# A change to a kernel

A Trainium2 kernel in Tile for eight cores. Each change is traced through the code before it is run; then its result is given, and at the end why.

## The inputs

From the reference program:

~~~python
kernel_name = 'mk_flamingo_gated_d1_seqx_r8_5dbd93'
~~~

The reference program's inputs, by name, type and shape, before any split over the cores:

~~~text
x: bfloat16 [8, 128, 256]
ctx_2048: bfloat16 [8, 128, 256]
g_xattn: bfloat16 [1]
g_ffn: bfloat16 [1]
L0_xattn_ssm_kernel: bfloat16 [16, 256]
L0_xattn_D: bfloat16 [16]
L0_ffn_w_norm: bfloat16 [256]
L0_ffn_w_router: bfloat16 [256, 32]
L0_ffn_w_gate: bfloat16 [32, 256, 176]
L0_ffn_w_up: bfloat16 [32, 256, 176]
L0_ffn_w_down: bfloat16 [32, 176, 256]
L0_ffn_sw_gate: bfloat16 [256, 704]
L0_ffn_sw_up: bfloat16 [256, 704]
L0_ffn_sw_down: bfloat16 [704, 256]
L0_ffn_w_shared_gate: bfloat16 [256, 1]
~~~

## The kernel

This version passes the check below.

~~~python
import numpy as np
import ml_dtypes
import concourse.bass as bass
from concourse import mybir
from concourse.libnrt import (
    PhysicalAddress,
    get_dma_mask_from_physical,
    logical_to_physical_core_id,
)
ACT = mybir.ActivationFunctionType
ALU = mybir.AluOpType
BF = mybir.dt.bfloat16
F32 = mybir.dt.float32
ALL8 = ("core_a", "core_b", "hbm")
NCORE = 8
P = 128
FR = mybir.dt.float32r
POOL = mybir.EngineType.Pool
SP = mybir.EngineType.SP
ACTE = mybir.EngineType.Activation
GROUP4 = ("core_b", "hbm")
def input_shard_spec():
    return {
        "x": (None, ALL8, None),
        "ctx_2048": (None, ALL8, None),
        "L0_xattn_ssm_kernel": (ALL8, None),
        "L0_xattn_D": (ALL8,),
        "L0_ffn_w_gate": (GROUP4, None, None),
        "L0_ffn_w_up": (GROUP4, None, None),
        "L0_ffn_w_down": (GROUP4, None, None),
    }
def _order_tables():
    b = np.arange(P) // 16
    r = np.arange(P) % 16
    before_b = b[:, None] < b[None, :]
    same_b = b[:, None] == b[None, :]
    before_r = r[:, None] < r[None, :]
    t = np.stack([before_b | (same_b & before_r), before_b | same_b, before_b], axis=1)
    return t.astype(np.float32).astype(ml_dtypes.bfloat16)
def kernel(tc, ins, outs):
    nc = tc.nc
    order_t = nc.inline_tensor(_order_tables(), name="order_tab")
    with (
        tc.sbuf_pool(name="sb", bufs=1) as sb,
        tc.psum_pool(name="ps", bufs=1) as ps,
        tc.tile_pool(name="dr", bufs=1, space=bass.MemoryType.DRAM) as dr,
    ):
        _body(tc, nc, ins, outs[0], sb, ps, order_t, dr)
def _arms(tc, engines):
    for arm in tc.SwitchCoreId(engines, n=128):
        chip = arm.logical - arm.logical % NCORE
        yield arm, arm.logical % NCORE, chip
def _to(arm, chip, rank):
    dst = logical_to_physical_core_id(chip + rank, arm.node_id_4)
    pa = PhysicalAddress.from_phys(dst)
    return pa, get_dma_mask_from_physical(arm.pa.phys, dst)
def _body(tc, nc, ins, out, sb, ps, order_t, dr):
    def S(shape, dt, name):
        return sb.tile(shape, dt, name=name)
    def bank(shape, dt=F32):
        return ps.tile(shape, dt, tag="bank", bufs=6, name="bank")
    def acc(shape, dt=F32):
        return ps.tile(shape, dt, tag="acc", bufs=2, name="acc")
    xin = S([P, 3, 2, P], BF, "xin")
    gm_all = S([P, NCORE, 64], BF, "gm_all")
    part_in = S([P, 3, 256], BF, "part_in")
    fin_dr = dr.tile([8, P, 256], BF, name="fin_dr")
    with tc.collective(
        replica_groups=[list(range(NCORE))],
        shared_outs=[xin[:], gm_all[:], part_in[:], fin_dr[:]],
        sems=6,
    ) as cc, tc.manual_schedule():
        _compute(tc, nc, ins, out, S, bank, acc, order_t, cc, xin, gm_all, part_in, fin_dr)
def _compute(tc, nc, ins, out, S, bank, acc, order_t, cc, xin, gm_all, part_in, fin_dr):
    s_x, s_g, s_f, s_f1, *s_p = cc.sems
    ksb = S([1, 2, P], BF, "ksb")
    d_sb = S([1, 2], BF, "d_sb")
    kpad = S([1, 256, 2], F32, "kpad")
    ctx_sb = S([P, 256], BF, "ctx_sb")
    x_sb = S([P, 256], BF, "x_sb")
    ta_bf = S([P, 2, P], BF, "ta_bf")
    ta = S([P, 2, P], FR, "ta")
    tb = S([P, P, 2], F32, "tb")
    ident = S([P, P], BF, "ident")
    ident32 = S([P, P], F32, "ident32")
    flip = S([P, P], BF, "flip")
    mhalf = S([P, 1], F32, "mhalf")
    warm = S([P, 512], BF, "warm")
    gts = S([P, 2], BF, "gts")
    tg = S([P, 2], F32, "tg")
    wn = S([P, 2], BF, "wn")
    wn32 = S([P, 2], F32, "wn32")
    wr = S([P, 2, 32], BF, "wr")
    wsg = S([P, 2, 1], BF, "wsg")
    rw = S([P, 2, 34], FR, "rw")
    order_sb = S([P, 3, P], BF, "order_sb")
    swg = S([P, 2, 704], BF, "swg")
    swu = S([P, 2, 704], BF, "swu")
    swd = S([P, 6, 256], BF, "swd")
    wg = S([P, 2, 8 * 176], BF, "wg")
    wu = S([P, 2, 8 * 176], BF, "wu")
    wd = S([P, 11, 256], BF, "wd")
    xT = S([P, 2, P], BF, "xT")
    xTr = S([P, 2, P], FR, "xTr")
    gm = S([P, 64], BF, "gm")
    part_out = S([P, 3, 256], BF, "part_out")
    fin = S([P, 256], BF, "fin")
    ksrc = ins["L0_xattn_ssm_kernel"]
    nc.sync.dma_start(out=ksb[:], in_=ksrc[:, 0:P].rearrange("(o h) l -> o h l", o=1))
    nc.scalar.dma_start(out=d_sb[:], in_=ins["L0_xattn_D"][:].rearrange("(o h) -> o h", o=1))
    nc.sync.dma_start(out=x_sb[:], in_=ins["x"][:, :, :].rearrange("b r l -> (b r) l"))
    nc.scalar.dma_start(out=ctx_sb[:], in_=ins["ctx_2048"][:, :, :].rearrange("b r l -> (b r) l"))
    wsrc = [
        (w[:].rearrange("p k (e f) -> p k e f", f=176)[:, k], ins[n][:, :, :].rearrange("e (p k) f -> p k e f", k=2)[:, k])
        for w, n in ((wg, "L0_ffn_w_gate"), (wu, "L0_ffn_w_up"))
        for k in range(2)
    ]
    k_ap = ksrc[:, :]
    nc.sync.dma_start(
        out=ta_bf[:], in_=bass.AP(k_ap.tensor, k_ap.offset + 1, [[1, P], [256, 2], [1, P]])
    )
    nc.sync.dma_start(out=wsrc[0][0][:, 0:4], in_=wsrc[0][1][:, 0:4])
    dum = S([1, 2], F32, "dum")
    nc.vector.memset(warm[:], 0.0)
    nc.vector.memset(dum[:], 0.0)
    nc.scalar.activation(dum[:, 0:1], dum[:, 1:2], ACT.Silu)
    nc.vector.memset(kpad[:, 0:P], 0.0)
    pid = nc.vector.partition_id()
    e0 = 8 * (pid % 4)
    nc.gpsimd.memset(ident32[:], 0.0)
    nc.gpsimd.affine_select(
        out=ident32[:], in_=ident32[:], compare_op=ALU.not_equal, fill=1.0, base=0,
        pattern=[[-1, P]], channel_multiplier=1,
    )
    nc.gpsimd.tensor_copy(ident[:], ident32[:])
    nc.gpsimd.memset(flip[:], 0.0)
    nc.gpsimd.affine_select(
        out=flip[:], in_=flip[:], compare_op=ALU.not_equal, fill=1.0, base=1 - P,
        pattern=[[1, P]], channel_multiplier=1,
    )
    nc.gpsimd.memset(mhalf[:], -0.5)
    def warm_up(n):
        wp = bank([P, 512])
        for _ in range(n):
            nc.tensor.matmul(wp[:], lhsT=warm[:, 0:P], rhs=warm[:], start=True, stop=True)
    def rsqrt(v, eps, nm):
        r = S([P, 1], F32, nm + "r")
        if eps is None:
            nc.gpsimd.tensor_tensor(r[:], v, mhalf[:], ALU.pow)
            return r
        t = S([P, 1], F32, nm + "t")
        nc.vector.tensor_scalar(t[:], v, eps, None, ALU.add)
        nc.gpsimd.tensor_tensor(r[:], t[:], mhalf[:], ALU.pow)
        return r
    nc.vector.tensor_copy(kpad[:, P:256].rearrange("o l h -> o h l"), ksb[:])
    nc.vector.tensor_add(kpad[:, P], ksb[:, :, 0], d_sb[:])
    w_at = []
    for d in range(4):
        reg = nc.vector.alloc_register(f"core{d}")
        if d:
            nc.vector.reg_alu(reg, pid, d, ALU.bitwise_xor)
        else:
            nc.vector.reg_mov(reg, pid)
        at = []
        for mul, add, top_val in ((8, 0, 56), (64, e0, 472)):
            r = nc.vector.alloc_register(f"at{d}_{mul}")
            nc.vector.reg_mul(r, reg, mul)
            if mul == 64:
                nc.vector.reg_add(r, r, add)
            at.append(nc.vector.snap(r, donate=True, min_val=0, max_val=top_val))
        w_at.append(at)
    p_ap = kpad[:]
    nc.sync.dma_start(
        out=tb[:].rearrange("m l h -> m (l h)"), in_=bass.AP(p_ap.tensor, p_ap.offset + 2 * P, [list(p_ap.ap[0]), [-2, P], [1, 2 * P]])
    )
    for i, n in enumerate(("g_xattn", "g_ffn")):
        nc.sync.dma_start(out=gts[:, i : i + 1], in_=ins[n][:].partition_broadcast(P))
    nc.sync.dma_start(out=wsrc[0][0][:, 4:8], in_=wsrc[0][1][:, 4:8])
    nc.sync.dma_start(out=wsrc[1][0], in_=wsrc[1][1])
    nc.sync.dma_start(out=wn[:], in_=ins["L0_ffn_w_norm"][:].rearrange("(p k) -> p k", k=2))
    nc.sync.dma_start(out=wr[:], in_=ins["L0_ffn_w_router"][:, :].rearrange("(p k) e -> p k e", k=2))
    nc.sync.dma_start(out=wsg[:], in_=ins["L0_ffn_w_shared_gate"][:, :].rearrange("(p k) e -> p k e", k=2))
    nc.sync.dma_start(out=wsrc[2][0], in_=wsrc[2][1])
    nc.sync.dma_start(out=wsrc[3][0], in_=wsrc[3][1])
    nc.sync.dma_start(out=order_sb[:], in_=order_t[:, :, :])
    mvq = S([P, 2], F32, "mvq")
    stq = S([P, 6], F32, "stq")
    nc.vector.bn_stats(stq[:], x_sb[:])
    nc.vector.bn_aggr(mvq[:], stq[:])
    rq = rsqrt(mvq[:, 1:2], 1e-5, "q")
    q_sb = S([P, 256], FR, "q_sb")
    nc.vector.tensor_scalar(q_sb[:], x_sb[:], mvq[:, 0:1], None, ALU.subtract)
    warm_up(7)
    kT = S([P, 2, P], BF, "kT")
    ktp = bank([P, 2, P], BF)
    for mc in range(2):
        nc.tensor.transpose(ktp[:, mc], ctx_sb[:, mc * P : (mc + 1) * P], ident[:])
    tap = bank([P, 2, P])
    nc.tensor.matmul(tap[:], lhsT=flip[:], rhs=ta_bf[:], start=True, stop=True)
    nc.vector.tensor_copy(kT[:], ktp[:])
    nc.scalar.copy(ta[:], tap[:])
    diagq = S([P, P], FR, "diagq")
    nc.scalar.activation(diagq[:], ident32[:], ACT.Copy, scale=rq[:])
    warm_up(3)
    kv = S([P, 2, 2, 512], FR, "kv")
    def products(eng, mc, h):
        kk = kT[:, mc].rearrange("p (b h i) -> p h b i", b=8, h=2)[:, h]
        eng.tensor_tensor(
            kv[:, mc, h].rearrange("p (b i j) -> p b i j", b=8, i=8),
            kk.unsqueeze(3).broadcast_to([P, 8, 8, 8]),
            kk.unsqueeze(2).broadcast_to([P, 8, 8, 8]),
            ALU.mult,
        )
    products(nc.vector, 0, 0)
    products(nc.gpsimd, 1, 0)
    products(nc.vector, 0, 1)
    products(nc.gpsimd, 1, 1)
    qtp = bank([P, 2, P])
    for lc in range(2):
        nc.tensor.matmul(qtp[:, lc], lhsT=q_sb[:, lc * P : (lc + 1) * P], rhs=diagq[:], start=True, stop=True)
    qT = S([P, 2, P], F32, "qT")
    nc.scalar.copy(qT[:], qtp[:])
    tbr = tb[:].bitcast(FR)
    z = S([P, 2, 8, P], FR, "z")
    identg = S([P, P], FR, "identg")
    xa = [acc([P, P]), acc([P, P])]
    cut = {(0, 0): (0, 8), (0, 1): (0, 4, 8), (1, 0): (0, 8), (1, 1): (0, 6, 8)}
    yps = {k: [bank([P, 8, j - i, 8]) for i, j in zip(c, c[1:])] for k, c in cut.items()}
    def conv(lc, h, mc):
        w = ta[:, h] if lc > mc else tbr[:, :, h]
        c = cut[lc, h]
        for y, i, j in reversed(list(zip(yps[lc, h], c, c[1:]))):
            rhs = kv[:, mc, h].rearrange("p (b ij) -> p b ij", b=8)[:, :, 8 * i : 8 * j]
            nc.tensor.matmul(y[:], lhsT=w, rhs=rhs, start=(mc == 0), stop=(mc == lc))
    def times_q(eng, lc, h, i0, i1):
        c = cut[lc, h]
        n = max(n for n in range(len(c) - 1) if c[n] <= i0)
        y = yps[lc, h][n][:, :, i0 - c[n] : i1 - c[n]]
        if eng is nc.gpsimd:
            y_sb = S([P, 8, i1 - i0, 8], F32, f"y{lc}{h}{i0}")
            nc.scalar.copy(y_sb[:], y)
            y = y_sb[:]
        eng.tensor_mul(
            z[:, lc].rearrange("p i (b h j) -> p h b i j", b=8, h=2)[:, h, :, i0:i1],
            y,
            qT[:, lc].rearrange("p (b h i) -> p h b i", b=8, h=2)[:, h, :, i0:i1]
            .unsqueeze(3).broadcast_to([P, 8, i1 - i0, 8]),
        )
    x1 = S([P, 2, P], F32, "x1")
    st1 = S([P, 2, 6], F32, "st1")
    mv1 = S([P, 2], F32, "mv1")
    def sum_i(lc, i0, i1):
        for i in range(i0, i1):
            nc.tensor.matmul(xa[lc][:], lhsT=z[:, lc, i], rhs=identg[:], start=False, stop=(i == 7))
    conv(0, 0, 0)
    conv(1, 0, 0)
    conv(0, 1, 0)
    conv(1, 0, 1)
    for lc in range(2):
        nc.tensor.matmul(
            xa[lc][:], lhsT=ident[:], rhs=x_sb[:, lc * P : (lc + 1) * P], start=True, stop=False
        )
    nc.scalar.activation(tg[:], gts[:], ACT.Tanh)
    nc.scalar.activation(identg[:], ident32[:], ACT.Copy, scale=tg[:, 0:1])
    times_q(nc.vector, 0, 0, 0, 4)
    times_q(nc.vector, 0, 1, 0, 4)
    times_q(nc.vector, 0, 0, 4, 8)
    times_q(nc.gpsimd, 0, 1, 4, 8)
    conv(1, 1, 0)
    conv(1, 1, 1)
    times_q(nc.gpsimd, 1, 1, 6, 8)
    sum_i(0, 0, 8)
    nc.gpsimd.tensor_copy(wn32[:], wn[:])
    nc.gpsimd.tensor_copy(rw[:, :, 0:32], wr[:])
    nc.gpsimd.tensor_copy(rw[:, :, 32:33], wsg[:])
    nc.gpsimd.tensor_copy(rw[:, :, 33:34], wsg[:])
    times_q(nc.vector, 1, 0, 0, 4)
    times_q(nc.vector, 1, 1, 0, 4)
    times_q(nc.vector, 1, 0, 4, 8)
    times_q(nc.vector, 1, 1, 4, 6)
    sum_i(1, 0, 8)
    nc.vector.bn_stats(st1[:, 0], xa[0][:])
    eps1 = 1e-11 / (1.0 + 1e-6)
    nc.vector.tensor_scalar(st1[:, 0, 2:3], st1[:, 0, 2:3], 256.0 * eps1, None, ALU.add)
    nc.scalar.copy(x1[:, 0], xa[0][:])
    nc.vector.bn_stats(st1[:, 1], xa[1][:])
    nc.vector.bn_aggr(mv1[:], st1[:])
    rs = rsqrt(mv1[:, 1:2], None, "s")
    x1f = x1[:].rearrange("p a l -> p (a l)")
    xc = S([P, 256], FR, "xc")
    diag = S([P, P], FR, "diag")
    for lc in range(2):
        nc.vector.tensor_scalar(xc[:, lc * P : (lc + 1) * P], xa[lc][:], mv1[:, 0:1], None, ALU.subtract)
    nc.scalar.copy(x1[:, 1], xa[1][:])
    nc.vector.tensor_scalar(diag[:], ident32[:], rs[:], (1.0 + 1e-6) ** -0.5, ALU.mult, ALU.mult)
    warm_up(6)
    for k in range(2):
        xnp = bank([P, P])
        nc.tensor.matmul(xnp[:], lhsT=xc[:, k::2], rhs=diag[:], start=True, stop=True)
        if k == 0:
            nc.scalar.activation(xT[:, k], xnp[:], ACT.Copy, scale=wn32[:, k : k + 1])
            xnp0 = xnp
        else:
            nc.vector.tensor_scalar(xT[:, k], xnp[:], wn32[:, k : k + 1], None, ALU.mult)
            nc.vector.tensor_scalar(xTr[:, 0], xnp0[:], wn32[:, 0:1], None, ALU.mult)
            nc.scalar.activation(xTr[:, k], xnp[:], ACT.Copy, scale=wn32[:, k : k + 1])
    for arm, me, chip in _arms(tc, [POOL]):
        for d in (1, 2, 3):
            pa, mask = _to(arm, chip, me ^ d)
            cc.remote_dma(
                xin[:, d - 1], xT[:], remote_sem=s_x, pid=pa.pnc, routing_id=pa.rid, dma_engine_mask=mask
            )
    cc.wait_inc(s_x, 48, acquire=[xin[:]])
    r1 = rsqrt(mv1[:, 1:2], 1e-5 - eps1, "r1")
    r1t = S([P, 1], F32, "r1t")
    nc.gpsimd.tensor_mul(r1t[:], r1[:], tg[:, 1:2])
    base = S([P, 256], F32, "base")
    nc.gpsimd.tensor_scalar(base[:], x1f, mv1[:, 0:1], r1t[:], ALU.subtract, ALU.mult)
    nc.gpsimd.tensor_add(base[:], base[:], x1f)
    h_own = S([P, 11, P], BF, "h_own")
    hs_own = S([P, 11, P], BF, "hs_own")
    hs = S([P, 11, 384], BF, "hs")
    h1 = S([P, 11, 384], BF, "h1")
    hw_own = S([P, 11, P], BF, "hw_own")
    hw = S([P, 11, 384], BF, "hw")
    wbc = S([P, 4, P], BF, "wbc")
    def own_mm(w, s0, s1):
        dst = bank([P, s1 - s0, P])
        for s in range(s0, s1):
            for k in range(2):
                nc.tensor.matmul(
                    dst[:, s - s0], lhsT=w[:, k, s::11], rhs=xT[:, k], start=(k == 0), stop=(k == 1)
                )
        return dst
    cuts = ((0, 4), (4, 8), (8, 11))
    own_g = [own_mm(wg, 0, 4)]
    lg = acc([P, 34])
    for k in range(2):
        nc.tensor.matmul(lg[:], lhsT=xTr[:, k], rhs=rw[:, k], start=(k == 0), stop=(k == 1))
    own_g += [own_mm(wg, *c) for c in cuts[1:]]
    own_u = [own_mm(wu, *c) for c in cuts]
    top = S([P, 8], F32, "top")
    nc.vector.max(top[:], lg[:, 0:32])
    nq = S([P, 1], F32, "nq")
    nc.vector.tensor_scalar(nq[:], top[:, 0:1], -0.25, None, ALU.mult)
    th = S([P, 32], F32, "th")
    nc.scalar.activation(th[:], lg[:, 0:32], ACT.Tanh, bias=nq[:], scale=0.25)
    ths = S([P, 1], F32, "ths")
    nc.scalar.activation(ths[:], lg[:, 32:33], ACT.Tanh, scale=0.5)
    nc.scalar.activation(hs_own[:, 0:4], own_g[0][:], ACT.Silu)
    nc.vector.tensor_scalar(gm[:, 32:64], lg[:, 0:32], top[:, 3:4], None, ALU.is_ge)
    den = S([P, 32], F32, "den")
    nc.vector.tensor_scalar(den[:], th[:], -1.0, 1.0, ALU.mult, ALU.add)
    nc.vector.reciprocal(den[:], den[:])
    rt = S([P, 32], F32, "rt")
    nc.vector.scalar_tensor_tensor(rt[:], th[:], 1.0, den[:], ALU.add, ALU.mult)
    ex = S([P, 32], F32, "ex")
    zs = S([P, 1], F32, "zs")
    nc.scalar.activation(ex[:], rt[:], ACT.Square, accum_out=zs[:])
    for (s0, s1), gp in zip(cuts[1:], own_g[1:]):
        nc.scalar.activation(hs_own[:, s0:s1], gp[:], ACT.Silu)
    nc.vector.tensor_mul(h_own[:, 0:4], own_u[0][:], hs_own[:, 0:4])
    rz = S([P, 1], F32, "rz")
    nc.vector.reciprocal(rz[:], zs[:])
    nc.vector.scalar_tensor_tensor(gm[:, 0:32], ex[:], rz[:], gm[:, 32:64], ALU.mult, ALU.mult)
    sg_tg = S([P, 1], F32, "sg_tg")
    i_g = cc.remote_dma_broadcast_einops(gm_all[:], gm[:], remote_sem=s_g, repeat="R p f -> S p R f")
    cc.wait_inc(s_g, i_g, acquire=[gm_all[:]])
    for (s0, s1), up in zip(cuts[1:], own_u[1:]):
        nc.vector.tensor_mul(h_own[:, s0:s1], up[:], hs_own[:, s0:s1])
    def gate_up(s, between=None):
        gp = bank([P, 3, P])
        for k in range(2):
            nc.tensor.matmul(gp[:], lhsT=wg[:, k, s::11], rhs=xin[:, :, k], start=(k == 0), stop=(k == 1))
        if between:
            between()
        up = bank([P, 3, P])
        for k in range(2):
            nc.tensor.matmul(up[:], lhsT=wu[:, k, s::11], rhs=xin[:, :, k], start=(k == 0), stop=(k == 1))
        nc.scalar.activation(hs[:, s], gp[:].rearrange("p a t -> p (a t)"), ACT.Silu)
        return up
    def times_up(s, up):
        nc.vector.tensor_mul(h1[:, s], up[:].rearrange("p a t -> p (a t)"), hs[:, s])
    def weigh(s, eng):
        eng.tensor_mul(hw[:, s], h1[:, s], wbc[:, 1:4].rearrange("p a t -> p (a t)"))
    for s in range(2):
        times_up(s, gate_up(s))
    mine = S([P, 8, 8], BF, "mine")
    nc.vector.tensor_copy(mine[:], gm_all[:, :, 32:64][:, :, bass.ds(e0, 8)])
    nc.gpsimd.memset(swd[0:64, 5, :], 0.0)
    nc.gpsimd.tensor_scalar(sg_tg[:], ths[:], 0.5, 0.5, ALU.mult, ALU.add)
    nc.gpsimd.tensor_mul(sg_tg[:], sg_tg[:], tg[:, 1:2])
    nc.gpsimd.tensor_copy(swg[0:1, 0, 0:1], mine[0:1, 0, 0:1])
    nc.sync.dma_start(out=swg[:], in_=ins["L0_ffn_sw_gate"][:, :].rearrange("(p k) f -> p k f", k=2))
    nc.sync.dma_start(out=swu[:], in_=ins["L0_ffn_sw_up"][:, :].rearrange("(p k) f -> p k f", k=2))
    nc.sync.dma_start(
        out=wd[:],
        in_=ins["L0_ffn_w_down"][:, :, :].rearrange("e f c -> (e f) c").rearrange("(n s) c -> n s c", s=11),
    )
    sd = ins["L0_ffn_sw_down"]
    nc.sync.dma_start(out=swd[:, 0:5, :], in_=sd[0:640, :].rearrange("(s p) c -> p s c", p=P))
    nc.sync.dma_start(out=swd[64:128, 5, :], in_=sd[640:704, :])
    times_up(2, gate_up(2))
    pos = acc([P, 8, 8])
    def positions():
        mms = [(0, slice(0, 8), None)]
        mms += [(1, slice(c + 1, 8), c) for c in range(7)]
        mms += [(2, slice(0, c), c) for c in range(1, 8)]
        for n, (t, cols, c) in enumerate(mms):
            rhs = mine[:] if c is None else mine[:, c : c + 1].broadcast_to([P, cols.stop - cols.start, 8])
            nc.tensor.matmul(
                pos[:, cols], lhsT=order_sb[:, t], rhs=rhs, start=(n == 0), stop=(n == len(mms) - 1)
            )
    up3 = gate_up(3, positions)
    w_exp = S([P, 4, 8, 16], BF, "w_exp")
    gmf = gm_all[:].rearrange("p c e -> p (c e)")
    posf = pos[:].rearrange("p c e -> p (c e)")
    for d, (p_at, g_at) in enumerate(w_at):
        nc.vector.scalar_tensor_tensor(
            w_exp[:, d],
            posf[:, bass.ds(p_at, 8)].unsqueeze(2).broadcast_to([P, 8, 16]),
            128.0,
            gmf[:, bass.ds(g_at, 8)].unsqueeze(2).broadcast_to([P, 8, 16]),
            ALU.is_lt,
            ALU.mult,
        )
    times_up(3, up3)
    up4 = gate_up(4)
    wbp = acc([P, 4, P])
    for d in range(4):
        nc.tensor.matmul(
            wbp[:, d], lhsT=w_exp[:, d].rearrange("p e f -> p (e f)"), rhs=ident[:], start=True, stop=True
        )
    nc.scalar.copy(wbc[:], wbp[:])
    times_up(4, up4)
    for s in range(5, 11):
        times_up(s, gate_up(s))
        if s == 5:
            for i in range(6):
                weigh(i, nc.gpsimd)
        if s >= 7:
            weigh(s - 1, nc.vector)
    weigh(10, nc.vector)
    sh = S([P, 6, P], BF, "sh")
    shg = S([P, 6, P], BF, "shg")
    def shared(c0, c1):
        gp = bank([P, c1 - c0, P])
        up = bank([P, c1 - c0, P])
        for w, dst in ((swg, gp), (swu, up)):
            for c in range(c0, c1):
                f0 = min(128 * c, 576)
                for k in range(2):
                    nc.tensor.matmul(
                        dst[:, c - c0], lhsT=w[:, k, f0 : f0 + P], rhs=xT[:, k], start=(k == 0), stop=(k == 1)
                    )
        nc.scalar.activation(shg[:, c0:c1], gp[:], ACT.Silu)
        nc.vector.tensor_mul(sh[:, c0:c1], up[:], shg[:, c0:c1])
    for d in (1, 2, 3):
        ap = acc([P, 256])
        for n, s in enumerate((0, 1, 2, 6, 3, 7, 8, 4, 9, 5, 10)):
            nc.tensor.matmul(
                ap[:], lhsT=hw[:, s, (d - 1) * P : d * P], rhs=wd[:, s], start=(n == 0), stop=(n == 10)
            )
        nc.scalar.activation(part_out[:, d - 1], ap[:], ACT.Copy, scale=tg[:, 1:2])
        for arm, me, chip in _arms(tc, [POOL]):
            pa, mask = _to(arm, chip, me ^ d)
            cc.remote_dma(
                part_in[:, d - 1], part_out[:, d - 1], remote_sem=s_p[d // 3],
                pid=pa.pnc, routing_id=pa.rid, dma_engine_mask=mask,
            )
    cc.wait_inc(s_p[0], 32, acquire=[part_in[:, 0:2]])
    cc.wait_inc(s_p[1], 16, acquire=[part_in[:, 2]])
    nc.vector.tensor_mul(hw_own[:], h_own[:], wbc[:, 0:1].broadcast_to([P, 11, P]))
    shared(0, 4)
    shared(4, 6)
    acco = acc([P, 256])
    for s in range(11):
        nc.tensor.matmul(acco[:], lhsT=hw_own[:, s], rhs=wd[:, s], start=(s == 0), stop=(s == 10))
    for d in range(3):
        nc.gpsimd.tensor_add(base[:], base[:], part_in[:, d])
    nc.vector.scalar_tensor_tensor(base[:], acco[:], tg[:, 1:2], base[:], ALU.mult, ALU.add)
    shp = [bank([P, P]), bank([P, P])]
    for j, sp in enumerate(shp):
        cols = slice(j * P, j * P + P)
        for c in range(6):
            nc.tensor.matmul(sp[:], lhsT=sh[:, c], rhs=swd[:, c, cols], start=(c == 0), stop=(c == 5))
        nc.vector.scalar_tensor_tensor(fin[:, cols], sp[:], sg_tg[:], base[:, cols], ALU.mult, ALU.add)
    for arm, me, chip in _arms(tc, [POOL, SP, ACTE]):
        if me != 0:
            pa, mask = _to(arm, chip, 0)
            cc.remote_dma(
                fin_dr[:, 16 * me : 16 * me + 16, :], fin[:], remote_sem=(s_f, s_f1)[me // 4],
                pid=pa.pnc, routing_id=pa.rid, dma_engine_mask=mask,
            )
            continue
        nc.sync.dma_start(out=out[:, 0:16, :], in_=fin[:])
        for ranks, sem, eng in ((range(4, 8), s_f1, nc.sync), (range(1, 4), s_f, nc.scalar)):
            n = sum(
                get_dma_mask_from_physical(
                    logical_to_physical_core_id(chip + r, arm.node_id_4), arm.pa.phys
                ).bit_count()
                for r in ranks
            )
            rows = slice(16 * ranks[0], 16 * ranks[-1] + 16)
            cc.wait_inc(sem, n, acquire=[fin_dr[:, rows]])
            eng.dma_start(out=out[:, rows, :], in_=fin_dr[:, rows])
~~~

## The check

Each version is built for the chip and then run in the instruction-level simulator with its race detector on. The run must end, and the outputs must be finite and agree with the reference within bounds. A version can fail by a data race, a semaphore race, a deadlock, NaN or inf, wrong values, a read of memory that it has not written, or a refusal by the build. The simulator fills memory that was never written with NaN and refuses most reads of bytes that still belong to an earlier tile. Tile gives a tile its slot at its first write; tiles of one tag take their slots in the order in which the code first writes them, while other ready work may be reordered; a deadlock over slots is found when the kernel is built. The race detector takes semaphore waits and drains, with what follows from them, as order. Queue order serves between TensorE's matmuls and transposes, except in the row-tile case below; on another engine it does not order a compute instruction's write after an earlier compute instruction's read, whatever the distance. It also counts as data races, when nothing orders them, two engines on one PSUM bank and 32-partition quadrant, reads included; two matmuls from different row tiles of one tiling mode into one bank and quadrant; and two Pool instructions in which different Q7 cores both read or both write the same 16 partitions, the cores being counted from each operand's start partition. A wait on an engine's compute instruction covers its earlier compute instructions. Most reads of SBUF or PSUM bytes last written under another tensor's name are refused, padding included.

## Change 1, to the kernel above

~~~diff
--- before.py
+++ after.py
@@ -127,6 +127,21 @@
     nc.vector.memset(kpad[:, 0:P], 0.0)
     pid = nc.vector.partition_id()
     e0 = 8 * (pid % 4)
+    w_at = []
+    for d in range(4):
+        reg = nc.vector.alloc_register(f"core{d}")
+        if d:
+            nc.vector.reg_alu(reg, pid, d, ALU.bitwise_xor)
+        else:
+            nc.vector.reg_mov(reg, pid)
+        at = []
+        for mul, add, top_val in ((8, 0, 56), (64, e0, 472)):
+            r = nc.vector.alloc_register(f"at{d}_{mul}")
+            nc.vector.reg_mul(r, reg, mul)
+            if mul == 64:
+                nc.vector.reg_add(r, r, add)
+            at.append(nc.vector.snap(r, donate=True, min_val=0, max_val=top_val))
+        w_at.append(at)
     nc.gpsimd.memset(ident32[:], 0.0)
     nc.gpsimd.affine_select(
         out=ident32[:], in_=ident32[:], compare_op=ALU.not_equal, fill=1.0, base=0,
@@ -154,21 +169,6 @@
         return r
     nc.vector.tensor_copy(kpad[:, P:256].rearrange("o l h -> o h l"), ksb[:])
     nc.vector.tensor_add(kpad[:, P], ksb[:, :, 0], d_sb[:])
-    w_at = []
-    for d in range(4):
-        reg = nc.vector.alloc_register(f"core{d}")
-        if d:
-            nc.vector.reg_alu(reg, pid, d, ALU.bitwise_xor)
-        else:
-            nc.vector.reg_mov(reg, pid)
-        at = []
-        for mul, add, top_val in ((8, 0, 56), (64, e0, 472)):
-            r = nc.vector.alloc_register(f"at{d}_{mul}")
-            nc.vector.reg_mul(r, reg, mul)
-            if mul == 64:
-                nc.vector.reg_add(r, r, add)
-            at.append(nc.vector.snap(r, donate=True, min_val=0, max_val=top_val))
-        w_at.append(at)
     p_ap = kpad[:]
     nc.sync.dma_start(
         out=tb[:].rearrange("m l h -> m (l h)"), in_=bass.AP(p_ap.tensor, p_ap.offset + 2 * P, [list(p_ap.ap[0]), [-2, P], [1, 2 * P]])
@@ -198,9 +198,9 @@
     tap = bank([P, 2, P])
     nc.tensor.matmul(tap[:], lhsT=flip[:], rhs=ta_bf[:], start=True, stop=True)
     nc.vector.tensor_copy(kT[:], ktp[:])
-    nc.scalar.copy(ta[:], tap[:])
     diagq = S([P, P], FR, "diagq")
     nc.scalar.activation(diagq[:], ident32[:], ACT.Copy, scale=rq[:])
+    nc.scalar.copy(ta[:], tap[:])
     warm_up(3)
     kv = S([P, 2, 2, 512], FR, "kv")
     def products(eng, mc, h):
@@ -433,14 +433,13 @@
         )
     nc.scalar.copy(wbc[:], wbp[:])
     times_up(4, up4)
+    weigh(0, nc.vector)
+    for s in (1, 2, 3, 4, 8):
+        weigh(s, nc.gpsimd)
     for s in range(5, 11):
         times_up(s, gate_up(s))
-        if s == 5:
-            for i in range(6):
-                weigh(i, nc.gpsimd)
-        if s >= 7:
-            weigh(s - 1, nc.vector)
-    weigh(10, nc.vector)
+        for i in {6: (5,), 7: (6,), 8: (7,), 9: (9,), 10: (10,)}.get(s, ()):
+            weigh(i, nc.vector)
     sh = S([P, 6, P], BF, "sh")
     shg = S([P, 6, P], BF, "shg")
     def shared(c0, c1):
@@ -457,7 +456,7 @@
         nc.vector.tensor_mul(sh[:, c0:c1], up[:], shg[:, c0:c1])
     for d in (1, 2, 3):
         ap = acc([P, 256])
-        for n, s in enumerate((0, 1, 2, 6, 3, 7, 8, 4, 9, 5, 10)):
+        for n, s in enumerate((0, 1, 2, 5, 6, 3, 7, 4, 9, 8, 10)):
             nc.tensor.matmul(
                 ap[:], lhsT=hw[:, s, (d - 1) * P : d * P], rhs=wd[:, s], start=(n == 0), stop=(n == 10)
             )
@@ -478,7 +477,9 @@
         nc.tensor.matmul(acco[:], lhsT=hw_own[:, s], rhs=wd[:, s], start=(s == 0), stop=(s == 10))
     for d in range(3):
         nc.gpsimd.tensor_add(base[:], base[:], part_in[:, d])
-    nc.vector.scalar_tensor_tensor(base[:], acco[:], tg[:, 1:2], base[:], ALU.mult, ALU.add)
+    for j in range(2):
+        cols = slice(j * P, j * P + P)
+        nc.vector.scalar_tensor_tensor(base[:, cols], acco[:, cols], tg[:, 1:2], base[:, cols], ALU.mult, ALU.add)
     shp = [bank([P, P]), bank([P, P])]
     for j, sp in enumerate(shp):
         cols = slice(j * P, j * P + P)
~~~

### Trace

1. The hunks in order.
   - Hunks 1 and 2 move the `w_at` register block on the vector queue from after the `kpad` writes to just after `e0`.
   - Hunk 3 swaps two scalar instructions: `diagq` (SBUF) now comes before `ta` (a read of the PSUM tile `tap`, tag "bank").
   - Hunk 4 rearranges the `weigh` calls, which read `h1` and `wbc` and write `hw`. Slabs 0, 5, 6, 7, 9, 10 go to vector and 1, 2, 3, 4, 8 to gpsimd.
   - Hunk 5 changes the order of the slabs in the `ap` accumulation.
   - Hunk 6 splits the update of `base` from `acco` (tag "acc") into two halves of 128 columns.

2. Hunks 1 and 2: does the moved block use a name before it exists? It needs `pid` and `e0 = 8 * (pid % 4)`, and both lines stand directly above it. The loop gives d=0: `reg_mov`, and d=1..3: `reg_alu` with XOR. For each d it snaps `reg*8` (largest 56) and `reg*64 + e0` (largest 448+24 = 472), which agree with the `max_val` constants. Each register has its own name and is not rewritten after `snap`. The block touches no memory tile. The vector writes to `kpad` follow it with their operands unchanged, and the DMA into `tb` still stands after both of them. The register values are the same as before.

3. Hunk 3: can the swap close a cycle over the bank slots? The first writes of tag "bank" are `wp` (7 matmuls), `ktp`, `tap`, `wp` (3 matmuls), `qtp`, and then the six `yps` tiles. The activation `diagq` reads `ident32` (Pool) and `rq` (Pool, from `t` on vector). Its inputs come from `bn_stats`, `bn_aggr` and `rsqrt`, none of which needs `tap` or `ta`. So `diagq` finishes without `tap` being released, and the copy to `ta` follows. The `qtp` matmuls need `diagq` and `q_sb`. The first user of `ta` is `conv(1, 0, 0)`, much later. No instruction ahead of `diagq` waits on something behind it, so no cycle forms.

4. Hunk 4, coverage of `hw`. By hand: before the loop come slabs 0, 1, 2, 3, 4, 8. In the loop s=5 gives none, s=6 gives 5, s=7 gives 6, s=8 gives 7, s=9 gives 9, and s=10 gives 10. The union is 0..10, each once, so every slab of `hw` that the `ap` loop reads gets a write.

5. Hunk 4, sources of `h1`. `weigh(s, eng)` is `eng.tensor_mul(hw[:, s], h1[:, s], ...)`. Question: is `h1[:, s]` written before each call?
   - The writer is `times_up(s, up)`, with `nc.vector.tensor_mul(h1[:, s], up..., hs[:, s])`.
   - Before the new lines, the calls are `for s in range(2): times_up(s, gate_up(s))`, then `times_up(2, gate_up(2))`, `times_up(3, up3)` and `times_up(4, up4)`. Slabs 0..4 are written.
   - `weigh(0, nc.vector)` and the gpsimd calls for 1, 2, 3, 4 therefore have a writer ahead of them.
   - The last trip of `for s in (1, 2, 3, 4, 8)` is `weigh(8, nc.gpsimd)`. It reads columns 8*384 = 3072 to 3455 of each partition's row of `h1`.

6. Is there any earlier writer of `h1[:, 8]`? The tile comes from `S([P, 11, 384], BF, "h1")`, with no memset and no DMA into it. The only writer of slab 8 is `times_up(8, gate_up(8))`, at trip s=8 of `for s in range(5, 11)`, which the code traces after the `weigh` call. Dependencies are recorded in traced order. The pair is therefore a read followed by a write: the Pool read goes first and the vector write waits for it. No read-after-write edge exists to push the Pool instruction back. `tc.manual_schedule()` does not turn a later write into an earlier one. The read meets bytes that nobody has written.

7. Do those bytes hold another tile's data? The "sb" pool has `bufs=1`, `S` gives each tile its own name, and the pool stays open for the whole kernel. The bytes of `h1[:, 8]` have no previous owner visible in the code, so they are never-written memory, which the simulator fills with NaN. If such a read were let through, NaN would go into `hw[:, 8]`. From there it would go through the matmul with `s=8` into `ap`, into `part_out`, into the peers' `part_in`, into `base` and into the output. The first event is the unwritten read itself.

8. The other in-loop calls. At s=6, `times_up(5)` is already traced, so `weigh(5)` is sound. At s=7 `weigh(6)`, and at s=8 `weigh(7)`, follow their writers. At s=9, `weigh(9)` stands after `times_up(9, ...)` in the same trip, and s=10 is alike. `wbc` is written by `nc.scalar.copy(wbc[:], wbp[:])` before all of them. The operands are SBUF bf16, legal on Pool and on vector.

9. Hunk 5: the tuple (0, 1, 2, 5, 6, 3, 7, 4, 9, 8, 10) has 11 distinct entries. `start=(n == 0)` falls on slab 0 and `stop=(n == 10)` on slab 10. `hw` and `wd` are indexed by the same s, so the sum is only reordered.

10. Hunk 6: both halves take `acco[:, cols]` from PSUM as their single PSUM tensor, with `base[:, cols]` in SBUF. Columns 0..127 and 128..255 cover all 256, and the `fin` instructions on the same columns follow. `acco` is closed by `stop=(s == 10)` before either read, and both reads are on vector. The Pool additions into `base` precede them as traced accesses to the same tile.

11. Weighing. The register move, the scalar swap, the matmul order and the split update all hold. The fault in step 6 is certain on every schedule and every core, since `weigh(8, nc.gpsimd)` is traced ahead of the only write of `h1[:, 8]`. It is no race, because the later write is ordered behind the read. The forecast is a read of never-written memory; a report of it as NaN is the nearest alternative.

Verdict before the run: it reads memory that it has not written, or goes out of bounds (chance of passing: 3 in 100).

### Result

The version read memory that it had not written, or went out of bounds.

~~~text
concourse.bass_interp.WorkerFailure: Worker process crashed during simulation: 1 (exit code 1), 2 (exit code 1), 3 (exit code 1), 4 (exit code 1), 5 (exit code 1), 6 (exit code 1), 7 (exit code 1), 8 (exit code 1)
Worker 1 raised RuntimeError: Attempt to read data for sbuf tensor h1_738 (id: 68) accessed memory that's uninitialized
(The other workers' errors are in this exception's `raised`, and on stderr.)
~~~

## Trying a fix

Step 6 found this fault: the message's h1_738 is the tile `h1`, read by the early `weigh(8, nc.gpsimd)` before `times_up(8, ...)`. The repair must place that Pool call after its writer in trip s=8. Every other `weigh` call already follows its own writer.

~~~diff
--- before.py
+++ after.py
@@ -435,5 +435,5 @@
     times_up(4, up4)
     weigh(0, nc.vector)
-    for s in (1, 2, 3, 4, 8):
+    for s in (1, 2, 3, 4):
         weigh(s, nc.gpsimd)
     for s in range(5, 11):
@@ -441,4 +441,6 @@
         for i in {6: (5,), 7: (6,), 8: (7,), 9: (9,), 10: (10,)}.get(s, ()):
             weigh(i, nc.vector)
+        if s == 8:
+            weigh(8, nc.gpsimd)
     sh = S([P, 6, P], BF, "sh")
     shg = S([P, 6, P], BF, "shg")
~~~

The Pool product for slab 8 now gets a read-after-write dependency on `times_up(8, ...)`, and all 11 slabs of `hw` are still written once, before the `ap` loop. No tile is added. The Pool queue waits for vector work that needs nothing from the later Pool sends, so no cycle is expected. The remaining risk is a second fault in the register move, scalar swap or split of `base`, which the early stop could have hidden. Chance of passing: 93 in 100.

The patched version passed the check.

The run confirms that the patched version passes the check; it was not run on a chip. The patch cures the fault: the Pool product of slab 8 now waits for its writer. It keeps the change's split of slabs between vector and Pool and gives up only the early place of that one call. No run tested the register move, the scalar swap, the new matmul order or the split of `base` alone.

## Why change 1 failed

Tile orders a read behind writes already traced, and a write traced later waits for the read. Before the change, the Pool calls for slabs 0 to 5 stood after the `times_up` of trip s=5, `if s >= 7` weighed slab s-1, and `weigh(10, nc.vector)` stood after the loop, so each read had its writer ahead. The change put `weigh(8, nc.gpsimd)` before the loop whose trip s=8 holds the only write of `h1[:, 8]`, so that read had no write to wait for. The order comes from the code, the rule on unwritten memory from the check. A chip would be harmed (not run): Pool would multiply stale SBUF bytes into the sums.

The trace in hindsight. The forecast was right, and steps 5 and 6 decided it. The message settles step 7's doubt: the bytes were uninitialized, and the read itself stopped the run before any NaN reached an output. Recounted, the 472 bound, the columns 3072 to 3455, the 11 slabs of `hw` and the 11 entries of the matmul order hold. The patched version passed, which agrees with the trace's view that the other hunks are sound, though none was run alone. One remark in step 7 is false, without effect on the forecast: `S` does not give every tile its own name, since `rsqrt(mv1[:, 1:2], 1e-5 - eps1, "r1")` makes a tile named "r1t" and the next line makes another. The name "h1" is used once, so the step's conclusion about `h1` stands. Step 2's remark that the vector writes to `kpad` follow the moved block holds for the `tensor_copy` and the `tensor_add`; the memset of `kpad[:, 0:P]` stands ahead of the block, which changes nothing.

To carry over. When a change hoists or regroups per-slab calls around the loop that produces the slabs, list for each call the slab it reads and check that its producing trip is traced earlier; Tile orders a read only behind writes already traced.
